# A change to a kernel

A Trainium2 kernel in raw Bass. Each change is traced through the code before it is run; then its result is given, and at the end why.

## The inputs

From the reference program:

~~~python
kernel_name = 'mk_gnn_ffn_d1_gnn_r8_5dc0b3'
~~~

The reference program's inputs, by name, type and shape:

~~~text
x: float32 [6250, 512]
src: int32 [106250]
dst: int32 [106250]
L0_gnn_Wh: float32 [4, 512, 128]
L0_gnn_att_src: float32 [4, 128]
L0_gnn_att_dst: float32 [4, 128]
L0_gnn_bias_h: float32 [4, 128]
L0_gnn_W_out: float32 [512, 512]
L0_gnn_b_out: float32 [512]
L0_gnn_gamma: float32 [512]
L0_gnn_beta: float32 [512]
L0_ffn_Wr_sp: float32 [512, 8]
L0_ffn_br_sp: float32 [8]
L0_ffn_Wr_fq: float32 [512, 8]
L0_ffn_br_fq: float32 [8]
L0_ffn_Ws1: float32 [512, 256]
L0_ffn_bs1: float32 [256]
L0_ffn_Ws2: float32 [256, 512]
L0_ffn_bs2: float32 [512]
L0_ffn_W1_sp: float32 [8, 512, 256]
L0_ffn_b1_sp: float32 [8, 256]
L0_ffn_W2_sp: float32 [8, 256, 512]
L0_ffn_b2_sp: float32 [8, 512]
L0_ffn_W1_fq: float32 [8, 512, 256]
L0_ffn_b1_fq: float32 [8, 256]
L0_ffn_W2_fq: float32 [8, 256, 512]
L0_ffn_b2_fq: float32 [8, 512]
~~~

## The kernel

This version passes the check below. Parts that the changes do not touch are left out, as marked.

~~~python
from contextlib import ExitStack
import concourse.bass as bass
from concourse import mybir
F32 = mybir.dt.float32
BF16 = mybir.dt.bfloat16
I32 = mybir.dt.int32
ALU = mybir.AluOpType
ACT = mybir.ActivationFunctionType
AX_X = mybir.AxisListType.X
P = 128
N = 6250
D = 512
KD = D // P
H = 4
HD = D // H
E = 106250
NT = (N + P - 1) // P
NP = NT * P
# ... lines 19 to 23 left out
CP = 116
# ... lines 25 to 29 left out
FF = 256
NE = 8
CAP = 5120
ET = NT + NE - 1
assert NC * CP == U
def build(nc, a, out, scratch="Internal", phases=9):
    with ExitStack() as ctx:
        ctx.enter_context(nc.allow_non_contiguous_dma(reason="small columns and index rows"))
        def dram(name, shape, dt=F32):
            if scratch == "Internal":
                return nc.dram_tensor(name, shape, dt).ap()
            return nc.dram_tensor("dbg_" + name, shape, dt, kind=scratch).ap()
        held = []
        def sem(name):
            held.append(nc.alloc_semaphore(name))
            return held[-1]
# ... lines 46 to 49 left out
            nc.all_engine_barrier()
        def sems(name, n):
            return [sem(f"{name}{i}") for i in range(n)]
# ... lines 53 to 62 stand in the diff
                        fn(n - 1, s - lag + slots)
# ... lines 64 to 70 stand in the diff
                for lag, fn in stages:
                    if t - lag < total:
                        fn((t - lag) // slots, (t - lag) % slots)
        def earlier(eng, semaphores, n, s, back, each=1):
            if s >= back:
                eng.wait_ge(semaphores[s - back], (n + 1) * each)
            elif not isinstance(n, int) or n:
                eng.wait_ge(semaphores[s - back + len(semaphores)], n * each)
        def sb(stack, name, shape, dt=F32):
            return stack.enter_context(nc.sbuf_tensor(name, shape, dt))
        def ps(stack, name, shape, dt=F32):
            return stack.enter_context(nc.psum_tensor(name, shape, dt))
# ... lines 83 to 93 left out
        lg = sb(ctx, "lg", [P, NT, 2 * NE])
# ... lines 95 to 122 left out
                xl = sb(c, "xl", [P, S, D])
                xT = sb(c, "xT", [P, S, D])
                xp = sb(c, "xp", [P, S, D])
# ... lines 126 to 129 left out
                psT = ps(c, "psT", [P, 2, D])
                psX = ps(c, "psX", [P, 2, D])
                psA = ps(c, "psA", [P, 2, D])
                w_in, tmp_ready, wa_ready, x_zero, passed = sem("w_in"), sem("tmp_ready"), sem("wa_ready"), sem("x_zero"), sem("passedA")
# ... lines 134 to 145 left out
                        def load(n, j):
                            if is_last(n, j):
                                sp.wait_ge(x_zero, 1)
                                sp.dma_start(xin[0:LAST, j], a["x"][(NT - 1) * P:N, :]).then_inc(x_in[j], 16)
                            else:
                                reused(sp, xl_ready[j], n, n)
                                sp.dma_start(xin[:, j], a["x"][bass.ts(n * S + j, P), :]).then_inc(x_in[j], 16)
# ... lines 153 to 196 left out
                        def turn(n, j):
                            pe.wait_ge(xl_ready[j], n + 1)
                            earlier(pe, xT_ready, n, j, 2)
                            for k in range(KD):
                                last = nc.tensor.transpose(psT[:, j % 2, k * P:(k + 1) * P], xl[:, j, k * P:(k + 1) * P], ident[:])
                            last.then_inc(xlT_ready[j], 1)
# ... lines 203 to 218 left out
                        def store(n, j):
                            act.wait_ge(xp_ready[j], n * 2 + 2)
                            row = bass.ts(n * S + j, P)
                            act.dma_start(xp_d[row, :], xp[:, j]).then_inc(stored[j], 16)
                            act.dma_start(as_d[row, :], aN[:, bass.ds(n * S + j, 1), 0:H].rearrange("p a e -> p (a e)")).then_inc(stored[j], 16)
# ... lines 224 to 248 left out
                    sem("b1"), sem("key_b"), sem("gidx"), sem("rows_in"), sem("rows_f"), sem("tile_out"), sem("tile_in"))
# ... lines 250 to 347 left out
        def gather_logits():
# ... lines 349 to 351 left out
            W = NT * H
# ... lines 353 to 375 left out
                        def load(n, s):
                            reused(sp, onehots[s], n * 2, n)
                            units = bass.ds((n * S + s) * CU, CU)
                            sp.dma_start(dlb[:, s], dlb_d[units, :].rearrange("u e -> (u e)").partition_broadcast(P)).then_inc(rows_in[s], 16)
                            units = bass.ds((n * S + s) * CU, VT // 2)
                            sp.dma_start(lob[:, s], lob_d[units, :].rearrange("u e -> (u e)").partition_broadcast(P)).then_inc(rows_in[s], 16)
                            reused(sp, gathered[s], n * (16 * (CT - VT)), n)
                            sp.dma_start(ix[:, s], srcE[:, bass.ds((n * S + s) * CT + VT, CT - VT)]).then_inc(ix_in[s], 16)
# ... lines 384 to 599 left out
        def aggregate():
            S, LAG = 8, 3
            UT = 2
            with ExitStack() as c:
# ... lines 604 to 618 left out
                with nc.Block() as block:
# ... lines 620 to 690 left out
                    def _(pe):
                        def sum_unit(n, s):
                            earlier(pe, added, n, s, 4, each=2)
                            pe.wait_ge(onehot_ready[s], n * UT + UT)
                            for k in range(UT):
# ... lines 696 to 699 left out
                                last = nc.tensor.matmul(psS[:, s % 4, 0:9], onehot[:, s, k], x9[:, s, k],
                                                        start=(k == 0), stop=(k == UT - 1))
                            last.then_inc(summed[s], 1)
                        pipeline(pe, S, U, [(0, sum_unit)])
        def finish_nodes():
# ... lines 705 to 714 stand in the diff
                xp = sb(c, "xpF", [P, S, D])
                xin = sb(c, "xinF", [P, S, D])
                rT = sb(c, "rT", [P, 2, D])
                y = sb(c, "y", [P, 2, D])
# ... lines 719 to 734 stand in the diff
                y_summed, y_ready, st_ready, mv_ready = sems("y_summed", S), sems("y_readyF", S), sems("st_readyF", S), sems("mv_readyF", S)
# ... lines 736 to 754 stand in the diff
                            v = a[name].rearrange("h o -> (h o)") if name == "bias_h" else a[name]
                            sp.dma_start(to[:], v.partition_broadcast(P)).then_inc(w_in, 16)
                        sp.wait_ge(wT_turned, KD)
                        def load(n, j):
                            reused(sp, hT_turned[j], n, n)
                            tile = bass.ts(n * S + j, P)
                            sp.dma_start(xp[:, j], xp_d[tile, :]).then_inc(x_in[j], 16)
                            if is_last(n, j):
                                sp.wait_ge(x_zero, 1)
                                sp.dma_start(xin[0:LAST, j], a["x"][(NT - 1) * P:N, :]).then_inc(x_in[j], 16)
                            else:
                                reused(sp, x1b_ready[j], n, n)
                                reused(sp, xl_ready[j], n, n)
                                sp.dma_start(xin[:, j], a["x"][tile, :]).then_inc(x_in[j], 16)
                        pipeline(sp, S, NT, [(0, load)])
                    @block.gpsimd
                    def _(pool):
                        pool.wait_ge(w_in, 16 * LOADS)
                        def add_beta(n, j):
                            if is_last(n, j):
                                pool.wait_ge(x1b_ready[j], n)
# ... lines 776 to 779 left out
                        def deviation(which):
                            def fn(n, j):
# ... lines 782 to 791 left out
                    def _(dve):
# ... lines 793 to 804 left out
                        def heads(n, j):
# ... lines 806 to 813 left out
                            for h in range(H):
                                cols = slice(h * HD, (h + 1) * HD)
                                nc.vector.scalar_tensor_tensor(xp[:, j, cols], xp[:, j, cols], rsum[:, bass.ds(t, 1), h],
                                                               row["bias_h"][:, cols], ALU.mult, ALU.add).then_inc(hh_ready[j], 1)
                        def stats(v, which, n, j):
                            nc.vector.bn_stats(st[:, j, which], v).then_inc(st_ready[j], 1)
                            dve.wait_ge(st_ready[j], n * 2 + which + 1)
                            dve.sem_inc(passed, 1)
# ... lines 822 to 824 left out
                        def project(n, j):
# ... lines 826 to 829 left out
                            dve.sem_inc(passed, 1)
                            stats(y[:, j % 2], 0, n, j)
                        def residual(n, j):
# ... lines 833 to 841 left out
                            dve.sem_inc(passed, 1)
                            stats(xin[:, j], 1, n, j)
                        def normalise(n, j):
                            dve.wait_ge(rstd_ready[j], n * 2 + 2)
                            earlier(dve, xl_stored, n, j, 3, each=16)
# ... lines 847 to 857 stand in the diff
                        for k in range(KD):
                            if k >= 2:
                                pe.wait_ge(wT_ready, k - 1)
                            for o in range(KD):
                                last = nc.tensor.transpose(psT[:, k % 2, o * P:(o + 1) * P], wo[:, o, k * P:(k + 1) * P], ident[:])
                            last.then_inc(wT_turned, 1)
                        pe.wait_ge(wT_ready, KD)
                        def turn(to, rows):
                            for k in range(KD):
                                last = nc.tensor.transpose(to[:, k * P:(k + 1) * P], rows[:, k * P:(k + 1) * P], ident[:])
# ... lines 868 to 875 stand in the diff
                            for k in range(KD):
                                last = nc.tensor.matmul(psY[:, j % 2], rT[:, j % 2, k * P:(k + 1) * P], woT[:, k], start=(k == 0), stop=(k == KD - 1))
# ... lines 878 to 929 stand in the diff
                iota8 = sb(c, "iota8", [P, B2], I32)
                iota8f = sb(c, "iota8f", [P, B2])
                prow = sb(c, "prow", [P, 1], I32)
                real = sb(c, "real", [P, 1])
                far = sb(c, "far", [P, 1])
                toki = sb(c, "toki", [P, NT], I32)
# ... lines 936 to 941 left out
                br_in = sem("br_in")
# ... lines 943 to 954 left out
                sci = sb(c, "sci", [P, 2 * NT], I32)
                ecmp = sb(c, "ecmp", [1, 2, ET, NE])
                ef = sb(c, "ef", [1, 2, ET])
# ... lines 958 to 969 stand in the diff
                    @block.gpsimd
                    def _(pool):
                        nc.gpsimd.iota(iota8[:], [[0, 2], [1, NE]], base=0, channel_multiplier=0).then_inc(gz, 1)
                        nc.gpsimd.iota(prow[:], [[0, 1]], base=0, channel_multiplier=1).then_inc(gz, 1)
                        nc.gpsimd.iota(toki[:], [[P, NT]], base=0, channel_multiplier=1).then_inc(gz, 1)
                        nc.gpsimd.iota(jrow[:], [[1, ET]], base=0, channel_multiplier=0).then_inc(gz, 1)
                        nc.gpsimd.memset(ones[:], 1.0).then_inc(gz, 1)
                        nc.gpsimd.memset(fill[:], NP - 1).then_inc(gz, 1)
                        nc.gpsimd.memset(triu[:], 1.0).then_inc(gz, 1)
                        pool.wait_ge(gz, 7)
# ... lines 980 to 1016 stand in the diff
                        pe.wait_ge(g2, 1)
                        for m, w in enumerate(halves):
# ... lines 1019 to 1024 stand in the diff
                        def link(ins):
                            count[0] += 1
# ... lines 1027 to 1039 left out
                        nc.vector.memset(slotf[:], 0.0).then_inc(e_ready, 1)
# ... lines 1041 to 1045 left out
                        dve.wait_ge(e_done, 1)
# ... lines 1047 to 1049 left out
                        for m, w in enumerate(halves):
                            cols = (w.stop - w.start) * B2
# ... lines 1052 to 1077 left out
                        for b in range(2):
                            link(nc.vector.tensor_tensor(ecmp[:, b], ends[0:1, b].unsqueeze(1).to_broadcast([1, ET, NE]),
                                                         jrowf[:].unsqueeze(2).to_broadcast([1, ET, NE]), ALU.is_le))
# ... lines 1081 to 1093 stand in the diff
            with ExitStack() as c:
                ix = sb(c, "ixH", [P, S], I32)
                xr = sb(c, "xr", [P, S, D])
                xT = sb(c, "xTH", [P, 2, D])
# ... lines 1098 to 1101 left out
                psT = ps(c, "psTH", [P, 2, D])
                psU = ps(c, "psUH", [P, 2, D])
                psH = ps(c, "psHH", [P, 2, D])
                psD = ps(c, "psDH", [P, 2, D])
# ... lines 1106 to 1112 stand in the diff
                        return nc.values_load_multi_w_load_instructions(
                            erow[0:1, bass.ds(first, count)], [eng.engine], min_val=0, max_val=2 * NE - 1,
                            skip_runtime_bounds_check_because="a count of ends, held to the bank's experts")[1]
                    def load_round(n, j):
                        if j == 0 and not isinstance(n, int):
                            window[:] = load(n * S, 2 * S)
                    def expert(n, j, lag):
                        if isinstance(n, int):
# ... lines 1121 to 1133 stand in the diff
                            pool.wait_ge(ix_in[j], n * 16 + 16)
                            reused(pool, x_turned[j], n, n)
                            pool.sem_inc(passed, 1)
                            pool.indirect_dma_start(xr[:, j], None, xl_d, bass.IndirectOffsetOnAxis(ap=ix[:, j:j + 1], axis=0)
                                                    ).then_inc(x_in[j], 16)
# ... lines 1139 to 1145 stand in the diff
                            earlier(pe, xT_ready, n, j, 2)
                            for k in range(KD):
                                last = nc.tensor.transpose(psT[:, j % 2, k * P:(k + 1) * P], xr[:, j, k * P:(k + 1) * P], ident[:])
                            last.then_inc(x_turned[j], 1)
                        def up(n, j):
                            e = expert(n, j, UP)
                            pe.wait_ge(xT_ready[j], n + 1)
                            earlier(pe, h_biased, n, j, 2)
                            for k in range(KD):
                                last = nc.tensor.matmul(psU[:, j % 2, 0:FF], xT[:, j % 2, k * P:(k + 1) * P], w1[:, e, k],
                                                        start=(k == 0), stop=(k == KD - 1))
                            last.then_inc(up_summed[j], 1)
                        def turn_hidden(n, j):
                            pe.wait_ge(h_ready[j], n + 1)
                            earlier(pe, hT_ready, n, j, 2)
                            for f in range(FF // P):
                                last = nc.tensor.transpose(psH[:, j % 2, f * P:(f + 1) * P], hr[:, j % 2, f * P:(f + 1) * P], ident[:])
                            last.then_inc(h_turned[j], 1)
                        def down(n, j):
                            e = expert(n, j, DOWN)
                            pe.wait_ge(hT_ready[j], n + 1)
                            earlier(pe, y_ready, n, j, 2)
                            for f in range(FF // P):
# ... lines 1169 to 1175 stand in the diff
                            act.wait_ge(x_turned[j], n + 1)
                            earlier(act, up_summed, n, j, 2)
                            nc.scalar.copy(xT[:, j % 2], psT[:, j % 2]).then_inc(xT_ready[j], 1)
                        def gelu(n, j):
                            act.wait_ge(h_biased[j], n + 1)
                            earlier(act, h_turned, n, j, 2)
                            nc.scalar.activation(hr[:, j % 2], hp[:, j % 2], ACT.Gelu).then_inc(h_ready[j], 1)
                        def store(n, j):
                            act.wait_ge(y_ready[j], n + 1)
                            act.dma_start(y_d[bass.ts(n * S + j, P), :], y[:, j % 2]).then_inc(y_stored[j], 16)
                        pipeline(act, S, 2 * ET, [(0, copy_rows), (DOWN, store), (UP, gelu)])
                        for j in range(S):
# ... lines 1188 to 1194 stand in the diff
                            dve.wait_ge(up_summed[j], n + 1)
                            earlier(dve, h_ready, n, j, 2)
                            nc.vector.tensor_tensor(hp[:, j % 2], psU[:, j % 2, 0:FF], b1[:, e], ALU.add).then_inc(h_biased[j], 1)
                        def copy_hidden(n, j):
                            dve.wait_ge(h_turned[j], n + 1)
                            earlier(dve, down_summed, n, j, 2)
                            nc.vector.tensor_copy(hT[:, j % 2], psH[:, j % 2, 0:FF]).then_inc(hT_ready[j], 1)
                        def bias_down(n, j):
                            e = expert(n, j, DOWN)
# ... lines 1204 to 1210 stand in the diff
                ix = sb(c, "ixI", [P, S, 2], I32)
                yb = sb(c, "yb", [P, S, 2, D])
                z = sb(c, "zI", [P, S, D])
                ix_in, y_in, z_in = sems("ix_inI", S), sems("y_inI", S), sems("z_inI", S)
                part, o_ready, stored, passed = sems("partI", S), sems("o_ready", S), sems("storedI", S), sem("passedI")
                with nc.Block() as block:
                    @block.sync
                    def _(sp):
                        def load(n, s):
                            reused(sp, y_in[s], n * 32, n)
                            sp.dma_start(ix[:, s], slot[:, bass.ds(n * S + s, 1)].rearrange("p a b -> p (a b)")).then_inc(ix_in[s], 16)
                            reused(sp, stored[s], n * 16, n)
                            sp.dma_start(z[:, s], z_d[bass.ts(n * S + s, P), :]).then_inc(z_in[s], 16)
                        pipeline(sp, S, NT, [(0, load)])
                    @block.gpsimd
                    def _(pool):
                        def gather(n, s):
                            pool.wait_ge(ix_in[s], n * 16 + 16)
                            reused(pool, o_ready[s], n, n)
                            pool.sem_inc(passed, 1)
# ... lines 1231 to 1235 left out
                    def _(dve):
                        def add(n, s):
                            dve.wait_ge(z_in[s], n * 16 + 16)
                            dve.wait_ge(y_in[s], n * 32 + 32)
                            first, second = (gate[:, bass.ds((n * S + s) * 2 + b, 1)] for b in range(2))
                            nc.vector.scalar_tensor_tensor(z[:, s], yb[:, s, 0], first, z[:, s], ALU.mult, ALU.add).then_inc(part[s], 1)
# ... lines 1242 to 1245 left out
                    def _(act):
                        def store(n, s):
                            act.wait_ge(o_ready[s], n + 1)
                            if isinstance(n, int) and n * S + s == NT - 1:
                                act.dma_start(out[(NT - 1) * P:N, :], z[0:LAST, s]).then_inc(stored[s], 16)
                            else:
                                act.dma_start(out[bass.ts(n * S + s, P), :], z[:, s]).then_inc(stored[s], 16)
                        pipeline(act, S, NT, [(0, store)])
                        for s in range(S):
                            act.wait_ge(stored[s], 16 * ((NT - 1 - s) // S + 1))
# ... lines 1256 to 1258 left out
        if phases >= 2:
            with ExitStack() as soft:
# ... lines 1261 to 1279 left out
                if scratch != "Internal" and phases == 2:
                    x9_d = dram("x9_d", [P, TU, 9])
                    with nc.Block() as block:
                        @block.sync
                        def _(sp):
                            x9o = sem("x9o")
                            sp.dma_start(x9_d, x9E[:]).then_inc(x9o, 16)
# ... lines 1287 to 1292 stand in the diff
            with sums:
                with edges:
                    acc = acc[:].rearrange("p (t d) -> p t d", d=D)
                    phase(aggregate)
                if scratch != "Internal" and phases == 3:
                    acc_d, accs_d = dram("acc_d", [P, NT, D]), dram("accs_d", [P, NT, 9])
                    with nc.Block() as block:
                        @block.sync
                        def _(sp):
                            x9o = sem("x9o")
# ... lines 1303 to 1307 left out
            if phases > 4:
                gate = sb(ctx, "gate", [P, 2 * NT])
                slot = sb(ctx, "slot", [P, NT, 2], I32)
# ... lines 1311 to 1322 stand in the diff
_INS = {"x": "x", "src": "src", "dst": "dst", "Wh": "L0_gnn_Wh", "att_src": "L0_gnn_att_src", "att_dst": "L0_gnn_att_dst",
        "bias_h": "L0_gnn_bias_h", "W_out": "L0_gnn_W_out", "b_out": "L0_gnn_b_out", "gamma": "L0_gnn_gamma",
        "beta": "L0_gnn_beta", "Wr_sp": "L0_ffn_Wr_sp", "br_sp": "L0_ffn_br_sp", "Wr_fq": "L0_ffn_Wr_fq",
        "br_fq": "L0_ffn_br_fq", "Ws1": "L0_ffn_Ws1", "bs1": "L0_ffn_bs1", "Ws2": "L0_ffn_Ws2", "bs2": "L0_ffn_bs2",
# ... lines 1327 to 1342 left out
~~~

## The check

Each version is built for the chip and then run in the instruction-level simulator with its race detector on. The run must end, and the outputs must be finite and agree with the reference within bounds. A version can fail by a data race, a semaphore race, a deadlock, NaN or inf, wrong values, a read of memory that it has not written, or a refusal by the build. The simulator fills memory that was never written with NaN and refuses most reads of bytes that still belong to an earlier tile.

## Change 1, to the kernel above

~~~diff
--- before.py
+++ after.py
@@ -53,10 +53,10 @@
         def reused(eng, semaphore, value, n):
             if not isinstance(n, int) or n:
                 eng.wait_ge(semaphore, value)
-        def pipeline(eng, slots, total, stages):
+        def pipeline(eng, slots, total, stages, loops=()):
             rounds = total // slots
-            def step(n, s):
-                for lag, fn in stages:
+            def step(n, s, more=()):
+                for lag, fn in (*more, *stages):
                     if s >= lag:
                         fn(n, s - lag)
                     elif not isinstance(n, int) or n:
@@ -64,7 +64,14 @@
             for n in range(2):
                 for s in range(slots):
                     step(n, s)
-            with eng.Fori(2, rounds) as i:
+            first = 2
+            for cut, more, at_cut in loops:
+                with eng.Fori(first, cut) as i:
+                    for s in range(slots):
+                        step(i, s, more)
+                at_cut()
+                first = cut
+            with eng.Fori(first, rounds) as i:
                 for s in range(slots):
                     step(i, s)
             for t in range(rounds * slots, total + max(lag for lag, _ in stages)):
@@ -705,10 +712,7 @@
             S = 6
             with ExitStack() as c:
                 woT = sb(c, "woT", [P, KD, D])
-                ws1 = sb(c, "ws1", [P, KD, FF])
-                ws2 = sb(c, "ws2", [P, FF // P, D])
                 wr = sb(c, "wr", [P, KD, 2 * NE])
-                bs1 = sb(c, "bs1", [P, FF // P])
                 row = {name: sb(c, "row_" + name, [P, D]) for name in ("bias_h", "b_out", "gamma", "beta", "bs2")}
                 eself = sb(c, "eself", [P, NT, H])
                 rsum = sb(c, "rsum", [P, NT, H])
@@ -719,16 +723,15 @@
                 x1b = sb(c, "x1b", [P, 3, D])
                 xl = sb(c, "xlF", [P, 3, D])
                 x2T = sb(c, "x2T", [P, 2, D])
-                hsT = sb(c, "hsT", [P, 2, FF])
                 st = sb(c, "stF", [P, S, 2, 6])
                 mv = sb(c, "mvF", [P, S, 2, 2])
                 ve = sb(c, "veF", [P, S, 2])
                 rstd = sb(c, "rstdF", [P, S, 2])
                 wo = xin[:, 0:KD]
                 psT = ps(c, "psTF", [P, 2, D])
+                psX = ps(c, "psXF", [P, 2, D])
                 psY = ps(c, "psYF", [P, 2, D])
-                psU = ps(c, "psUF", [P, 2, D])
-                psD = ps(c, "psDF", [P, 2, D])
+                psR = ps(c, "psRF", [P, 2, D])
                 w_in, wT_turned, wT_ready, sums_ready = sem("w_inF"), sem("wT_turned"), sem("wT_ready"), sem("sums_ready")
                 x_in, x_zero, passed = sems("x_inF", S), sem("x_zeroF"), sem("passedF")
                 self_added, hh_ready, hT_turned, hT_ready = sems("self_added", S), sems("hh_ready", S), sems("hT_turned", S), sems("hT_ready", S)
@@ -736,19 +739,15 @@
                 ve_ready, rstd_ready, norm_steps = sems("ve_readyF", S), sems("rstd_readyF", S), sems("norm_steps", S)
                 xb_ready, x1_ready, x1b_ready = sems("xb_ready", S), sems("x1_ready", S), sems("x1b_ready", S)
                 xl_ready, xl_turned, x2T_ready = sems("xl_readyF", S), sems("xl_turned", S), sems("x2T_ready", S)
-                up_summed, hs_ready, down_summed = sems("up_summed", S), sems("hs_ready", S), sems("down_summed", S)
-                z_ready, xl_stored, z_stored = sems("z_ready", S), sems("xl_stored", S), sems("z_stored", S)
-                LOADS = 13 - 2
-                R0 = FF
+                lg_summed, lg_ready, x2T_stored = sems("lg_summed", S), sems("lg_ready", S), sems("x2T_stored", S)
+                xl_stored, z_stored = sems("xl_stored", S), sems("z_stored", S)
+                LOADS = 8
                 def is_last(n, j):
                     return isinstance(n, int) and n * S + j == NT - 1
                 with nc.Block() as block:
                     @block.sync
                     def _(sp):
                         sp.dma_start(wo, a["W_out"].rearrange("(k p) i -> p k i", p=P)).then_inc(w_in, 16)
-                        sp.dma_start(ws1[:], a["Ws1"].rearrange("(k p) f -> p k f", p=P)).then_inc(w_in, 16)
-                        sp.dma_start(ws2[:], a["Ws2"].rearrange("(k p) o -> p k o", p=P)).then_inc(w_in, 16)
-                        sp.dma_start(bs1[:], a["bs1"].rearrange("(f p) -> p f", p=P)).then_inc(w_in, 16)
                         for b, bank in enumerate(("sp", "fq")):
                             sp.dma_start(wr[:, :, b * NE:(b + 1) * NE], a["Wr_" + bank].rearrange("(k p) e -> p k e", p=P)).then_inc(w_in, 16)
                         for name, to in row.items():
@@ -847,11 +846,7 @@
                             earlier(dve, xl_turned, n, j, 3)
                             nc.vector.tensor_scalar(xl[:, j % 3], xin[:, j], mv[:, j, 1, 0:1], rstd[:, j, 1:2],
                                                     ALU.subtract, ALU.mult).then_inc(xl_ready[j], 1)
-                        def total(n, j):
-                            dve.wait_ge(down_summed[j], n + 1)
-                            dve.wait_ge(x1b_ready[j], n + 1)
-                            nc.vector.tensor_tensor(x1b[:, j % 3], psD[:, j % 2], x1b[:, j % 3], ALU.add).then_inc(z_ready[j], 1)
-                        pipeline(dve, S, NT, [(4, normalise), (3, residual), (2, project), (0, heads), (5, total)])
+                        pipeline(dve, S, NT, [(4, normalise), (3, residual), (2, project), (0, heads)])
                     @block.tensor
                     def _(pe):
                         pe.wait_ge(w_in, 16 * LOADS)
@@ -868,8 +863,8 @@
                             return last
                         def turn_heads(n, j):
                             pe.wait_ge(hh_ready[j], n * 4 + 4)
-                            earlier(pe, hT_ready, n, j, 1)
-                            turn(psT[:, 0], xp[:, j]).then_inc(hT_turned[j], 1)
+                            earlier(pe, hT_ready, n, j, 2)
+                            turn(psT[:, j % 2], xp[:, j]).then_inc(hT_turned[j], 1)
                         def project(n, j):
                             pe.wait_ge(hT_ready[j], n + 1)
                             earlier(pe, y_ready, n, j, 2)
@@ -878,52 +873,42 @@
                             last.then_inc(y_summed[j], 1)
                         def turn_rows(n, j):
                             pe.wait_ge(xl_ready[j], n + 1)
-                            earlier(pe, x2T_ready, n, j, 1)
-                            turn(psT[:, 1], xl[:, j % 3]).then_inc(xl_turned[j], 1)
-                        def up(n, j):
+                            earlier(pe, x2T_ready, n, j, 2)
+                            turn(psX[:, j % 2], xl[:, j % 3]).then_inc(xl_turned[j], 1)
+                        def route(n, j):
                             pe.wait_ge(x2T_ready[j], n + 1)
-                            earlier(pe, hs_ready, n, j, 2, each=3)
+                            earlier(pe, lg_ready, n, j, 2)
                             for k in range(KD):
-                                nc.tensor.matmul(psU[:, j % 2, R0:R0 + 2 * NE], x2T[:, j % 2, k * P:(k + 1) * P], wr[:, k], start=(k == 0), stop=(k == KD - 1))
-                            for f in range(FF // P):
-                                for k in range(KD):
-                                    last = nc.tensor.matmul(psU[:, j % 2, f * P:(f + 1) * P], ws1[:, k, f * P:(f + 1) * P],
-                                                            x2T[:, j % 2, k * P:(k + 1) * P], start=(k == 0), stop=(k == KD - 1))
-                            last.then_inc(up_summed[j], 1)
-                        def down(n, j):
-                            pe.wait_ge(hs_ready[j], n * 3 + 3)
-                            earlier(pe, z_ready, n, j, 2)
-                            for f in range(FF // P):
-                                last = nc.tensor.matmul(psD[:, j % 2], hsT[:, j % 2, f * P:(f + 1) * P], ws2[:, f], start=(f == 0), stop=(f == FF // P - 1))
-                            last.then_inc(down_summed[j], 1)
-                        pipeline(pe, S, NT, [(4, turn_rows), (5, down), (4, up), (0, turn_heads), (1, project)])
+                                last = nc.tensor.matmul(psR[:, j % 2, 0:2 * NE], x2T[:, j % 2, k * P:(k + 1) * P], wr[:, k],
+                                                        start=(k == 0), stop=(k == KD - 1))
+                            last.then_inc(lg_summed[j], 1)
+                        pipeline(pe, S, NT, [(5, route), (4, turn_rows), (0, turn_heads), (1, project)])
                     @block.scalar
                     def _(act):
                         act.wait_ge(w_in, 16 * LOADS)
                         def copy_heads(n, j):
                             act.wait_ge(hT_turned[j], n + 1)
                             earlier(act, y_summed, n, j, 2)
-                            nc.scalar.copy(rT[:, j % 2], psT[:, 0]).then_inc(hT_ready[j], 1)
+                            nc.scalar.copy(rT[:, j % 2], psT[:, j % 2]).then_inc(hT_ready[j], 1)
                         def copy_rows(n, j):
                             act.wait_ge(xl_turned[j], n + 1)
-                            earlier(act, up_summed, n, j, 2)
-                            nc.scalar.copy(x2T[:, j % 2], psT[:, 1]).then_inc(x2T_ready[j], 1)
+                            earlier(act, lg_summed, n, j, 2)
+                            earlier(act, x2T_stored, n, j, 2, each=16)
+                            nc.scalar.copy(x2T[:, j % 2], psX[:, j % 2]).then_inc(x2T_ready[j], 1)
+                            act.wait_ge(x2T_ready[j], n + 1)
+                            act.dma_start(x2T_d[bass.ts(n * S + j, P), :], x2T[:, j % 2]).then_inc(x2T_stored[j], 16)
+                        def copy_logits(n, j):
+                            act.wait_ge(lg_summed[j], n + 1)
+                            nc.scalar.copy(lg[:, bass.ds(n * S + j, 1)].rearrange("p a e -> p (a e)"), psR[:, j % 2, 0:2 * NE]).then_inc(lg_ready[j], 1)
+                        def store(n, j):
                             act.wait_ge(xl_ready[j], n + 1)
                             act.dma_start(xl_d[bass.ts(n * S + j, P), :], xl[:, j % 3]).then_inc(xl_stored[j], 16)
-                        def gelu(n, j):
-                            act.wait_ge(up_summed[j], n + 1)
-                            earlier(act, down_summed, n, j, 2)
-                            for f in range(FF // P):
-                                cols = slice(f * P, (f + 1) * P)
-                                nc.scalar.activation(hsT[:, j % 2, cols], psU[:, j % 2, cols], ACT.Gelu, bias=bs1[:, f:f + 1]).then_inc(hs_ready[j], 1)
-                            nc.scalar.copy(lg[:, bass.ds(n * S + j, 1)].rearrange("p a e -> p (a e)"), psU[:, j % 2, R0:R0 + 2 * NE]).then_inc(hs_ready[j], 1)
-                        def store(n, j):
-                            act.wait_ge(z_ready[j], n + 1)
+                            act.wait_ge(x1b_ready[j], n + 1)
                             act.dma_start(z_d[bass.ts(n * S + j, P), :], x1b[:, j % 3]).then_inc(z_stored[j], 16)
-                        pipeline(act, S, NT, [(4, copy_rows), (4, gelu), (0, copy_heads), (5, store)])
+                        pipeline(act, S, NT, [(5, copy_logits), (4, store), (4, copy_rows), (0, copy_heads)])
                         for j in range(S):
-                            act.wait_ge(xl_stored[j], 16 * ((NT - 1 - j) // S + 1))
-                            act.wait_ge(z_stored[j], 16 * ((NT - 1 - j) // S + 1))
+                            for stored in (xl_stored, z_stored, x2T_stored):
+                                act.wait_ge(stored[j], 16 * ((NT - 1 - j) // S + 1))
         def route():
             B2 = 2 * NE
             with ExitStack() as c:
@@ -958,12 +943,24 @@
                 fill = sb(c, "fill", [P, 2 * ET], I32)
                 psC = ps(c, "psC", [P, 2, D])
                 psN = ps(c, "psN", [P, 2, D])
-                SB = 7
-                idx = sb(c, "idx", [P, SB, 2], I32)
-                tok = sb(c, "tok", [P, SB], I32)
+                S = 7
+                idx = sb(c, "idx", [P, S, 2], I32)
+                tok = sb(c, "tok", [P, S], I32)
+                free = rec[:, NE:].rearrange("p e c -> p (e c)")
+                xT, z = free[:, 0:S * D].rearrange("p (s d) -> p s d", d=D), free[:, S * D:2 * S * D].rearrange("p (s d) -> p s d", d=D)
+                free = free[:, 2 * S * D:]
+                ws1, ws2 = free[:, 0:KD * FF].rearrange("p (k f) -> p k f", f=FF), free[:, KD * FF:KD * FF + FF // P * D].rearrange("p (k o) -> p k o", o=D)
+                free = free[:, KD * FF + FF // P * D:]
+                ys, free = free[:, 0:2 * D].rearrange("p (s d) -> p s d", d=D), free[:, 2 * D:]
+                hsT, bs1 = free[:, 0:2 * FF].rearrange("p (s f) -> p s f", f=FF), free[:, 2 * FF:2 * FF + FF // P]
+                psU = ps(c, "psUG", [P, 2, D])
+                psD = ps(c, "psDG", [P, 2, D])
+                ws_in, xT_in, z_in = sem("ws_in"), sems("xT_inG", S), sems("z_inG", S)
+                up_summed, hs_ready, down_summed = sems("up_summedG", S), sems("hs_ready", S), sems("down_summedG", S)
+                ys_ready, z_ready, z_stored = sems("ys_ready", S), sems("z_ready", S), sems("z_storedG", S)
+                staged, scattered = sems("staged", S), sems("scattered", S)
                 g1, gz, g2, g3, g4, filled = sem("g1"), sem("gz"), sem("g2"), sem("g3"), sem("g4"), sem("filled")
-                e_ready, e_done, staged, scattered, perm_in, passed = (sem("e_ready"), sem("e_done"), sem("staged"), sem("scattered"),
-                                                                       sem("perm_in"), sem("passedG"))
+                e_ready, e_done, perm_in, passed = sem("e_ready"), sem("e_done"), sem("perm_in"), sem("passedG")
                 banks = "p t (b e) -> p (t b) e"
                 halves = (slice(0, NT // 2), slice(NT // 2, NT))
                 with nc.Block() as block:
@@ -980,37 +977,64 @@
                         nc.gpsimd.affine_select(out=triu[:], in_=triu[:], compare_op=ALU.is_ge, fill=0.0,
                                                 base=0, pattern=[[1, P]], channel_multiplier=-1).then_inc(gz, 1)
                         pool.wait_ge(filled, 16)
-                        def steps(n):
-                            pool.wait_ge(staged, n * 2 + 2)
+                        def total(n, j):
+                            pool.wait_ge(z_in[j], n * 16 + 16)
+                            pool.wait_ge(ys_ready[j], n + 1)
+                            nc.gpsimd.tensor_tensor(z[:, j], ys[:, j % 2], z[:, j], ALU.add).then_inc(z_ready[j], 1)
+                        def scatter(n, j):
+                            pool.wait_ge(staged[j], n * 2 + 2)
                             pool.sem_inc(passed, 1)
-                            for k in range(SB):
-                                for b in range(2):
-                                    pool.indirect_dma_start(perm_d, bass.IndirectOffsetOnAxis(ap=idx[:, k, b:b + 1], axis=0),
-                                                            tok[:, k:k + 1], None, bounds_check=2 * ET * P - 1,
-                                                            oob_is_err=False).then_inc(scattered, 16)
-                        steps(0)
-                        with pool.Fori(1, NT // SB) as i:
-                            steps(i)
-                        pool.wait_ge(scattered, NT * 32)
+                            for b in range(2):
+                                pool.indirect_dma_start(perm_d, bass.IndirectOffsetOnAxis(ap=idx[:, j, b:b + 1], axis=0),
+                                                        tok[:, j:j + 1], None, bounds_check=2 * ET * P - 1,
+                                                        oob_is_err=False).then_inc(scattered[j], 16)
+                        pipeline(pool, S, NT, [(0, total), (S, scatter)])
                     @block.sync
                     def _(sp):
                         for b, bank in enumerate(("sp", "fq")):
                             sp.dma_start(br[:, b * NE:(b + 1) * NE], a["br_" + bank].partition_broadcast(P)).then_inc(br_in, 16)
+                        sp.dma_start(ws1, a["Ws1"].rearrange("(k p) f -> p k f", p=P)).then_inc(ws_in, 16)
+                        sp.dma_start(ws2, a["Ws2"].rearrange("(k p) o -> p k o", p=P)).then_inc(ws_in, 16)
+                        sp.dma_start(bs1, a["bs1"].rearrange("(f p) -> p f", p=P)).then_inc(ws_in, 16)
                         sp.wait_ge(gz, 8)
                         sp.dma_start(perm_d.rearrange("(p j) a -> p (j a)", p=P), fill[:]).then_inc(filled, 16)
-                        for b, bank in enumerate(("sp", "fq")):
-                            for e in range(NE):
-                                sp.dma_start(w1[:, b * NE + e], a["W1_" + bank][e].rearrange("(k p) f -> p k f", p=P)).then_inc(banks_in, 16)
-                                sp.dma_start(w2[:, b * NE + e], a["W2_" + bank][e].rearrange("(k p) o -> p k o", p=P)).then_inc(banks_in, 16)
-                            sp.dma_start(b1[:, b * NE:(b + 1) * NE], a["b1_" + bank].partition_broadcast(P)).then_inc(banks_in, 16)
-                            sp.dma_start(b2[:, b * NE:(b + 1) * NE], a["b2_" + bank].partition_broadcast(P)).then_inc(banks_in, 16)
-                        sp.wait_ge(scattered, NT * 32)
+                        def load(n, j):
+                            tile = bass.ts(n * S + j, P)
+                            reused(sp, up_summed[j], n, n)
+                            sp.dma_start(xT[:, j], x2T_d[tile, :]).then_inc(xT_in[j], 16)
+                            reused(sp, z_stored[j], n * 16, n)
+                            sp.dma_start(z[:, j], z_d[tile, :]).then_inc(z_in[j], 16)
+                        def load_expert(n, j):
+                            if j == 0 and not isinstance(n, int):
+                                load_weights(sp, "sp", n - 2)
+                        for e in range(NE - NT // S + 2):
+                            load_weights(sp, "sp", NE - 1 - e)
+                        pipeline(sp, S, NT, [(0, load), (0, load_expert)])
+                        for j in range(S):
+                            sp.wait_ge(scattered[j], NT // S * 32)
                         sp.dma_start(perm[:], perm_d.rearrange("(j p) a -> p (j a)", p=P)).then_inc(perm_in, 16)
                         sp.wait_ge(perm_in, 16)
                     @block.scalar
                     def _(act):
                         act.wait_ge(e_ready, 1)
                         nc.scalar.activation(ex[:], ex[:], ACT.Exp).then_inc(e_done, 1)
+                        act.wait_ge(ws_in, 48)
+                        def gelu(n, j):
+                            act.wait_ge(up_summed[j], n + 1)
+                            earlier(act, down_summed, n, j, 2)
+                            for f in range(FF // P):
+                                cols = slice(f * P, (f + 1) * P)
+                                nc.scalar.activation(hsT[:, j % 2, cols], psU[:, j % 2, cols], ACT.Gelu, bias=bs1[:, f:f + 1]).then_inc(hs_ready[j], 1)
+                        def copy_down(n, j):
+                            act.wait_ge(down_summed[j], n + 1)
+                            earlier(act, z_ready, n, j, 2)
+                            nc.scalar.copy(ys[:, j % 2], psD[:, j % 2]).then_inc(ys_ready[j], 1)
+                        def store(n, j):
+                            act.wait_ge(z_ready[j], n + 1)
+                            act.dma_start(z_d[bass.ts(n * S + j, P), :], z[:, j]).then_inc(z_stored[j], 16)
+                        pipeline(act, S, NT, [(0, gelu), (1, copy_down), (3, store)])
+                        for j in range(S):
+                            act.wait_ge(z_stored[j], NT // S * 16)
                     @block.tensor
                     def _(pe):
                         pe.wait_ge(gz, 8)
@@ -1019,6 +1043,22 @@
                             cols = (w.stop - w.start) * B2
                             nc.tensor.matmul(psC[:, m, 0:cols], triu[:], oh[:, w].rearrange("p t e -> p (t e)"), start=True, stop=True)
                             nc.tensor.matmul(psN[:, m, 0:cols], ones[:], oh[:, w].rearrange("p t e -> p (t e)"), start=True, stop=True).then_inc(g3, 1)
+                        pe.wait_ge(ws_in, 48)
+                        def up(n, j):
+                            pe.wait_ge(xT_in[j], n * 16 + 16)
+                            earlier(pe, hs_ready, n, j, 2, each=2)
+                            for f in range(FF // P):
+                                for k in range(KD):
+                                    last = nc.tensor.matmul(psU[:, j % 2, f * P:(f + 1) * P], ws1[:, k, f * P:(f + 1) * P],
+                                                            xT[:, j, k * P:(k + 1) * P], start=(k == 0), stop=(k == KD - 1))
+                            last.then_inc(up_summed[j], 1)
+                        def down(n, j):
+                            pe.wait_ge(hs_ready[j], n * 2 + 2)
+                            earlier(pe, ys_ready, n, j, 2)
+                            for f in range(FF // P):
+                                last = nc.tensor.matmul(psD[:, j % 2], hsT[:, j % 2, f * P:(f + 1) * P], ws2[:, f], start=(f == 0), stop=(f == FF // P - 1))
+                            last.then_inc(down_summed[j], 1)
+                        pipeline(pe, S, NT, [(0, up), (1, down)])
                     @block.vector
                     def _(dve):
                         count = [0]
@@ -1081,13 +1121,11 @@
                             link(nc.vector.tensor_reduce(ef[:, b], ecmp[:, b], AX_X, ALU.add))
                             link(nc.vector.tensor_scalar(ef[:, b], ef[:, b], float(NE - 1), float(b * NE), ALU.min, ALU.add))
                         link(nc.vector.tensor_copy(erow[0:1, 4:], ef[:].rearrange("a b j -> a (b j)")))
-                        def steps(n):
-                            reused(dve, scattered, n * (SB * 32), n)
-                            nc.vector.tensor_copy(idx[:].rearrange("p k b -> p (k b)"), sci[:, bass.ds(n * (2 * SB), 2 * SB)]).then_inc(staged, 1)
-                            nc.vector.tensor_copy(tok[:], toki[:, bass.ds(n * SB, SB)]).then_inc(staged, 1)
-                        steps(0)
-                        with dve.Fori(1, NT // SB) as i:
-                            steps(i)
+                        def stage(n, j):
+                            reused(dve, scattered[j], n * 32, n)
+                            nc.vector.tensor_copy(idx[:, j], sci[:, bass.ds((n * S + j) * 2, 2)]).then_inc(staged[j], 1)
+                            nc.vector.tensor_copy(tok[:, j:j + 1], toki[:, bass.ds(n * S + j, 1)]).then_inc(staged[j], 1)
+                        pipeline(dve, S, NT, [(0, stage)])
         def experts():
             S = 4
             UP, DOWN = 1, 3
@@ -1106,7 +1144,7 @@
                 ix_in, x_in, x_turned, xT_ready = sems("ix_inH", S), sems("x_inH", S), sems("x_turnedH", S), sems("xT_readyH", S)
                 up_summed, h_biased, h_ready, h_turned = sems("up_summedH", S), sems("h_biased", S), sems("h_readyH", S), sems("h_turned", S)
                 hT_ready, down_summed, y_ready, y_stored = sems("hT_readyH", S), sems("down_summedH", S), sems("y_readyH", S), sems("y_storedH", S)
-                passed = sem("passedH")
+                passed, second_in = sem("passedH"), sem("second_in")
                 def experts_of(eng):
                     window = []
                     def load(first, count):
@@ -1121,13 +1159,19 @@
                             return load(S + n * S + j, 1)[0]
                         return window[S + j] if j + lag < S else window[j]
                     return load_round, expert
+                def first_bank(eng):
+                    eng.wait_ge(banks_in, 64 * NE)
+                    return [(ET // S, (), lambda: eng.wait_ge(second_in, 64 * NE))]
                 with nc.Block() as block:
                     @block.sync
                     def _(sp):
+                        def load_expert(n, j):
+                            if j == 0:
+                                load_weights(sp, "fq", n - 2, second_in)
                         def indices(n, j):
                             reused(sp, x_in[j], n * 16, n)
                             sp.dma_start(ix[:, j:j + 1], perm[:, bass.ds(n * S + j, 1)]).then_inc(ix_in[j], 16)
-                        pipeline(sp, S, 2 * ET, [(0, indices)])
+                        pipeline(sp, S, 2 * ET, [(0, indices)], [(2 + NE, [(0, load_expert)], lambda: None)])
                     @block.gpsimd
                     def _(pool):
                         def gather(n, j):
@@ -1139,7 +1183,7 @@
                         pipeline(pool, S, 2 * ET, [(0, gather)])
                     @block.tensor
                     def _(pe):
-                        pe.wait_ge(banks_in, 16 * BANK_LOADS)
+                        second_bank = first_bank(pe)
                         load_round, expert = experts_of(pe)
                         def turn_rows(n, j):
                             pe.wait_ge(x_in[j], n * 16 + 16)
@@ -1169,7 +1213,7 @@
                                 last = nc.tensor.matmul(psD[:, j % 2], hT[:, j % 2, f * P:(f + 1) * P], w2[:, e, f],
                                                         start=(f == 0), stop=(f == FF // P - 1))
                             last.then_inc(down_summed[j], 1)
-                        pipeline(pe, S, 2 * ET, [(0, load_round), (0, turn_rows), (DOWN, down), (UP, up), (2, turn_hidden)])
+                        pipeline(pe, S, 2 * ET, [(0, load_round), (0, turn_rows), (DOWN, down), (UP, up), (2, turn_hidden)], second_bank)
                     @block.scalar
                     def _(act):
                         def copy_rows(n, j):
@@ -1188,7 +1232,7 @@
                             act.wait_ge(y_stored[j], 16 * (2 * ET // S))
                     @block.vector
                     def _(dve):
-                        dve.wait_ge(banks_in, 16 * BANK_LOADS)
+                        second_bank = first_bank(dve)
                         load_round, expert = experts_of(dve)
                         def bias_up(n, j):
                             e = expert(n, j, UP)
@@ -1204,7 +1248,7 @@
                             dve.wait_ge(down_summed[j], n + 1)
                             earlier(dve, y_stored, n, j, 2, each=16)
                             nc.vector.tensor_tensor(y[:, j % 2], psD[:, j % 2], b2[:, e], ALU.add).then_inc(y_ready[j], 1)
-                        pipeline(dve, S, 2 * ET, [(0, load_round), (DOWN, bias_down), (UP, bias_up), (2, copy_hidden)])
+                        pipeline(dve, S, 2 * ET, [(0, load_round), (DOWN, bias_down), (UP, bias_up), (2, copy_hidden)], second_bank)
         def combine():
             S = 6
             with ExitStack() as c:
@@ -1287,6 +1331,7 @@
                             sp.wait_ge(x9o, 16)
         if phases >= 3:
             xl_d = dram("xl_d", [NP, D])
+            x2T_d = dram("x2T_d", [NP, D])
             z_d = dram("z_d", [NP, D])
             y_d = dram("y_d", [2 * ET * P, D])
             perm_d = dram("perm_d", [2 * ET * P, 1], I32)
@@ -1311,12 +1356,20 @@
                 perm = sb(ctx, "perm", [P, 2 * ET], I32)
                 erow = sb(ctx, "erow", [1, 4 + 2 * ET], I32)
                 with ExitStack() as weights:
-                    w1 = sb(weights, "w1", [P, 2 * NE, KD, FF])
-                    w2 = sb(weights, "w2", [P, 2 * NE, FF // P, D])
-                    b1 = sb(weights, "b1", [P, 2 * NE, FF])
-                    b2 = sb(weights, "b2", [P, 2 * NE, D])
+                    rec = sb(weights, "rec", [P, 2 * NE, KD * FF + FF // P * D + FF + D])
+                    W2, B1, B2 = KD * FF, KD * FF + FF // P * D, KD * FF + FF // P * D + FF
+                    w1 = rec[:, :, 0:W2].rearrange("p e (k f) -> p e k f", f=FF)
+                    w2 = rec[:, :, W2:B1].rearrange("p e (k o) -> p e k o", o=D)
+                    b1, b2 = rec[:, :, B1:B2], rec[:, :, B2:]
                     banks_in = ctx.enter_context(nc.semaphore("banks_in"))
-                    BANK_LOADS = 4 * NE + 4
+                    def load_weights(eng, bank, e, signal=banks_in):
+                        to, e = bass.ds(e + NE * (bank == "fq"), 1), bass.ds(e, 1)
+                        for rows, k in ((w1, "W1_"), (w2, "W2_")):
+                            eng.dma_start(rows[:, to].rearrange("p e k f -> p (e k) f"), a[k + bank][e].rearrange("e (k p) f -> p (e k) f", p=P)
+                                          ).then_inc(signal, 16)
+                        for rows, k in ((b1, "b1_"), (b2, "b2_")):
+                            eng.dma_start(rows[:, to].rearrange("p e f -> p (e f)"), a[k + bank][e].rearrange("e f -> (e f)").partition_broadcast(P)
+                                          ).then_inc(signal, 16)
                     phase(route)
                     phase(experts)
                 phase(combine)
~~~

### Trace

1. The diff, hunk by hunk.
 - `pipeline`: new `loops` argument that splits the `Fori` at cuts and can add stages (`more`).
 - `finish_nodes` allocations: drops `ws1, ws2, bs1, hsT, psU, psD`; adds `psX, psR`; adds sems `lg_summed, lg_ready, x2T_stored`; `LOADS = 8`.
 - DVE: `total` removed. PE: `turn_heads` uses `psT[:, j % 2]`, `turn_rows` uses `psX[:, j % 2]`, `route` replaces `up` and `down`. ACT: stores x2T, xl and x1b, and copies logits.
 - `route()`: `S = 7`; views of `rec[:, NE:]` named `xT, z, ws1, ws2, ys, hsT, bs1`; PSUM `psU, psD`; the shared FFN now runs here on PE, ACT and Pool; scatter and staging get per-slot semaphores; the sp bank is loaded by `load_weights`.
 - `experts()`: fq bank loads inside the loop, `second_in`, and a cut for PE and DVE.
 - Top level: `x2T_d`, `rec`, `load_weights`.

2. Constants. NT = ceil(6250/128) = 49, ET = 49 + 7 = 56, 2·ET = 112. In `route()`, rounds = 49 // 7 = 7. `finish_nodes` has S = 6, so 8 rounds and one tail tile. `experts` has S = 4, so 28 rounds.

3. `pipeline`. With `loops=()` it is the old form: n = 0, 1 unrolled, then `Fori(2, rounds)`. For `(S, scatter)` with lag 7, `s >= 7` is never true, so the branch `fn(n - 1, s - lag + slots)` gives `(n-1, s)`. The tail runs t = 49..55 and calls `scatter(6, 0..6)`. All 49 tiles are covered.

4. Loads in `finish_nodes`. W_out 1, wr 2, row entries 5, in total 8; `LOADS = 8` agrees. PSUM: psT, psX, psY, psR at 2 banks each give 8 banks, which is the limit.

5. Slots in `finish_nodes`. S = 6 is even, so tile t uses half t % 2 across a wrap too: t = 5 uses half 1 and t = 6 uses half 0. `turn_rows` waits `x2T_ready` two tiles back, `route` waits `lg_ready` two back, and `turn_heads` waits `hT_ready` two back. x2T is overwritten only after `earlier(act, lg_summed, n, j, 2)` and `earlier(act, x2T_stored, n, j, 2, each=16)`. The DMA of x2T follows `act.wait_ge(x2T_ready[j], n + 1)`. These reuses are ordered.

6. Removed `total` on DVE. It updated x1b in place; now `store` on ACT waits `x1b_ready` and reads it. The wait guarding Pool's next write of x1b is in lines left out. `z_stored` keeps its name, increment and count. The final loop waits all three stores, 9 for j = 0 and 8 otherwise, which matches 49 tiles.

7. Space in `rec`. One record is 1024 + 1024 + 256 + 512 = 2816 floats. `rec[:, NE:]` holds 8·2816 = 22528. The views need 3584 + 3584 + 1024 + 1024 + 1024 + 512 + 2 = 10754, so they fit. Only sp weights (records 0 to 7) are loaded during `route()`, so the views do not meet them. The total, 16·2816·4 = 180224 bytes, equals the old four arrays. PSUM in `route()`: psC, psN, psU, psD, 8 banks among the printed tensors.

8. Weight counts. `range(8 - 7 + 2)` loads e = 7, 6, 5; the loop at n = 2..6 loads 0..4. That is 8·4·16 = 512 = `64 * NE`. In `experts`, the cut at 10 gives n = 2..9, so e = 0..7 on `second_in`, again 512.

9. Does the PSUM reuse in `route()` hold with S = 7? Stage `up` writes `psU[:, j % 2]` after `earlier(pe, hs_ready, n, j, 2, each=2)`. Trips: t = 0 half 0, t = 1 half 1, t = 2 half 0 after hs_ready[0] ≥ 2, and so on; t = 6 is (0,6), half 0, after hs_ready[4] ≥ 2. Then t = 7 is (1,0): 0 % 2 = 0, half 0 again. Two consecutive tiles share the half, because 7 is odd.

10. What does t = 7 wait for? s = 0 < back = 2, so the wait is on `semaphores[0 - 2 + 7]` = hs_ready[5] ≥ 1·2, the gelu of tile 5 in half 1. The gelu of tile 6, which reads half 0, increments hs_ready[6]. PE's stages are `[(0, up), (1, down)]`, so at step 7 `up(1,0)` comes first and only afterwards `down(0,6)` waits hs_ready[6] ≥ 2. PE queue order therefore gives no help.

11. Could another wait order it? `up(1,0)` also waits xT_in[0] ≥ 32. SP issues that load after `reused(sp, up_summed[j], n, n)`, meaning up_summed[0] ≥ 1, and after the step-6 load, which in round 0 waits for nothing. Neither follows gelu(0,6). So PE writes psU half 0 while ACT reads it in `activation(hsT[:, j % 2, cols], psU[:, j % 2, cols], ...)`. The Trainium skill's PSUM page says any two of these engines on the same bank and quadrant at once collide, and that the hardware does not arbitrate.

12. Is it repeated? At every wrap: (n,6) then (n,0) of the next round, for n = 0..5. The middle trip (3,6) to (4,0) waits hs_ready[5] ≥ 8, again the wrong tile. j = 1 after a wrap waits slot 6, later on ACT than the j = 5 it needs, so that one is covered.

13. hsT has the same fault. `gelu(1,0)` writes hsT half 0 after down_summed[5] ≥ 1, while `down(0,6)` may still read half 0. Its wait up_summed[0] ≥ 2 is for `up(1,0)`, which precedes `down(0,6)` on PE. Likewise `copy_down(1,0)` writes ys half 0 after z_ready[5] ≥ 1, while Pool's `total(0,6)` reads it. psD differs: `down(1,0)` waits ys_ready[5] ≥ 1 but needs ys_ready[6]. hs_ready[0] ≥ 4 comes from gelu(1,0), issued on ACT before copy_down(0,6), so psD races too.

14. Deadlock? Step t of ACT needs PE `up(t)` and `down(t-1)`, and Pool's `total(t-3)`; DVE staging follows Pool's scatter of t - 7, and nothing waits back on DVE there. No cycle appears. In `experts`, S = 4 is even, and the cut at 56 // 4 = 14 falls exactly between the banks.

15. Build risks: `rows[:, to].rearrange("p e k f -> p (e k) f")` merges a size-1 dimension at a dynamic offset; `lg[:, bass.ds(..., 1)].rearrange("p a e -> p (a e)")` has the same shape of merge. Pool's `tensor_tensor` has only SBUF operands, so it is not refused for a PSUM operand. Nothing printed refuses the build.

16. Weighing. The missing order at the odd wrap exists on every schedule, first at tile 7 on psU half 0, PE write against ACT read. Wrong values could follow from the same fault, but the race detector would meet it first. The forecast is a data race in `route()`.

Verdict before the run: it fails with a data race (chance of passing: 4 in 100).

### Result

The version failed with a data race.

~~~text
PsumBankConflict: PSUM bank conflict (core 0): Activation READ(psUG) and the earlier PE WRITE(psUG) both use PSUM bank 4, partitions 0-31, and nothing orders them: the earlier instruction is PE instruction #6184 and engine Activation is only synchronized with PE instructions through #6174.
Prior Instruction I-8049 :  PE Matmult out=[dt.float32@psUG_set+128:[[1024, 128], [1, 128]]] in=[dt.float32@rec_set+22912:[[45056, 128], [1, 128]], dt.float32@rec_set+30592:[[45056, 128], [1, 128]]] start_tensor_calc=False stop_tensor_calc=True tile_size=(128, 128) tile_position=(0, 0)  update:S[up_summedG0]++1
Current Instruction I-7723 : ACT Activation wait:S[down_summedG4]>=1 out=[dt.float32@rec_set+32768:[[45056, 128], [1, 128]]] in=[dt.float32@psUG_set:[[1024, 128], [1, 128]], dt.float32@rec_set+33280:[[45056, 128], [1, 1]], 1, 0] func=ActivationFunctionType.Gelu  update:S[hs_ready6]++1
~~~

## Trying a fix

Steps 9 to 13 found this: Activation I-7723, updating hs_ready6, is gelu(0,6) reading psUG; PE I-8049, updating up_summedG0, is up(1,0), unordered after it. At slot 0 the previous user is one tile back, so all four ring guards need a back of 1 there.

~~~diff
--- before.py
+++ after.py
@@ -1022,5 +1022,5 @@
                         def gelu(n, j):
                             act.wait_ge(up_summed[j], n + 1)
-                            earlier(act, down_summed, n, j, 2)
+                            earlier(act, down_summed, n, j, min(2, j + 1))
                             for f in range(FF // P):
                                 cols = slice(f * P, (f + 1) * P)
@@ -1028,5 +1028,5 @@
                         def copy_down(n, j):
                             act.wait_ge(down_summed[j], n + 1)
-                            earlier(act, z_ready, n, j, 2)
+                            earlier(act, z_ready, n, j, min(2, j + 1))
                             nc.scalar.copy(ys[:, j % 2], psD[:, j % 2]).then_inc(ys_ready[j], 1)
                         def store(n, j):
@@ -1047,5 +1047,5 @@
                         def up(n, j):
                             pe.wait_ge(xT_in[j], n * 16 + 16)
-                            earlier(pe, hs_ready, n, j, 2, each=2)
+                            earlier(pe, hs_ready, n, j, min(2, j + 1), each=2)
                             for f in range(FF // P):
                                 for k in range(KD):
@@ -1055,5 +1055,5 @@
                         def down(n, j):
                             pe.wait_ge(hs_ready[j], n * 2 + 2)
-                            earlier(pe, ys_ready, n, j, 2)
+                            earlier(pe, ys_ready, n, j, min(2, j + 1))
                             for f in range(FF // P):
                                 last = nc.tensor.matmul(psD[:, j % 2], hsT[:, j % 2, f * P:(f + 1) * P], ws2[:, f], start=(f == 0), stop=(f == FF // P - 1))
~~~

Slot 0 now waits for slot 6 of the round before, the last user of half 0 in psU, hsT, psD and ys. The tighter waits could deadlock, but up(1,0) precedes down(0,6) on PE and needs only gelu(0,6); gelu(1,0) needs down(0,6), which needs nothing later. Counts and space stay as they were. The remaining risk is a fault in the new expert loads or in left-out lines that this race hid. Chance of passing: 84 in 100.

The patched version passed the check.

The pass shows that the four guards remove the reported conflict and bring no deadlock in the simulator; no chip ran it. The four hunks ran together, so none is proven alone. It cures the fault: each added order at slot 0 is one that the shared half needs. The forecast's "needs only gelu(0,6)" is false: `up(1,0)` also waits for `xT_in[0]` to reach 32.

## Why change 1 failed

The deciding rule is in the code: the reuse of a half must be ordered after its previous user, by a wait on that user or on something ordered after it. With `j % 2`, a wait two tiles back names that user at slot 0 only if the slot count is even. Guards of the same kind, two tiles back on `j % 2` halves, stood in `finish_nodes`, where `S = 6` protected them.

On a chip, a write that lands first makes the gelu of tile 6 read tile 7's sums. An overlap is a `PSUM_COLLISION` by the Trainium skill's PSUM page, with mostly wrong read data.

The trace in hindsight. The forecast was right. Steps 9 to 11 decided it; the wait on slot 5 is read from the code, as the message does not print it.

One aside in step 14 is false: "nothing waits back on DVE there". Pool's `scatter` has `pool.wait_ge(staged[j], n * 2 + 2)`, which DVE increments. There is still no cycle, because `stage(n, j)` needs only the scatter of round n - 1.

The further races in step 13, on hsT, ys and psD at the same wrap, follow from the code, but the message does not name them. The patched version guards all three together with psU, so its pass does not show each race by itself. That pass also settles, for the checker, the build doubts of step 15. Step 6 left Pool's x1b wait open as unprinted.

To carry over. When a pipeline gets a new slot count or new stages, run the wrap from the last slot to slot 0. A buffer picked by `j % 2` and guarded only by a wait two tiles back needs an even slot count. With an odd one, that wait at slot 0 names a tile of the other half, so slot 0 has to wait one tile back, unless something else orders it after that tile's use. Slot 1 is covered, as step 12 says, because its wait names a later tile on the same engine.
